# A change to a kernel

A Trainium2 kernel in raw Bass. Each change is traced through the code before it is run; then its result is given, and at the end why.

## The inputs

The reference program's inputs, by name, type and shape:

~~~text
L0_attn_x: float32 [1, 2048, 128]
L0_attn_Wq: float32 [128, 128]
L0_attn_bq: float32 [128]
L0_attn_Wk: float32 [128, 128]
L0_attn_Wv: float32 [128, 128]
L0_attn_bv: float32 [128]
L0_attn_Wo: float32 [128, 128]
L0_attn_bo: float32 [128]
L0_attn_lna_w: float32 [128]
L0_attn_lnb_w: float32 [128]
L0_attn_lnc_w: float32 [8]
L0_attn_lnd_w: float32 [8]
L0_attn_lq_w: float32 [8, 8]
L0_attn_lq_b: float32 [8]
L0_attn_lk_w: float32 [8, 8]
L0_attn_lk_b: float32 [8]
L0_attn_lv_w: float32 [8, 8]
L0_attn_lv_b: float32 [8]
L0_attn_threshold: float32 []
L0_attn_temp_base: float32 []
L0_attn_factor: float32 []
L0_ffn_router_w: float32 [8, 128]
L0_ffn_w_fc: float32 [8, 128, 512]
L0_ffn_b_fc: float32 [8, 512]
L0_ffn_w_proj: float32 [8, 512, 128]
L0_ffn_b_proj: float32 [8, 128]
L0_c: float32 [1, 128]
L0_wmod: float32 [128, 768]
L1_attn_W_in: float32 [64, 128]
L1_attn_W_out: float32 [128, 64]
L1_attn_log_decay: float32 [32]
L1_attn_frequencies: float32 [32]
L1_ffn_Wr: float32 [128, 8]
L1_ffn_br: float32 [8]
L1_ffn_ln_g: float32 [128]
L1_ffn_ln_b: float32 [128]
L1_ffn_W1: float32 [8, 128, 512]
L1_ffn_b1: float32 [8, 512]
L1_ffn_W2: float32 [8, 512, 128]
L1_ffn_b2: float32 [8, 128]
L1_c: float32 [1, 128]
L1_wmod: float32 [128, 768]
~~~

## The kernel

This version passes the check below. Parts that the changes do not touch are left out, as marked.

~~~python
from contextlib import ExitStack
import numpy as np
import concourse.bass as bass
from concourse import mybir
F32 = mybir.dt.float32
BF16 = mybir.dt.bfloat16
I32 = mybir.dt.int32
U32 = mybir.dt.uint32
ALU = mybir.AluOpType
ACT = mybir.ActivationFunctionType
AX = mybir.AxisListType
P = 128
# ... lines 13 to 43 left out
GROUPS = {"far": (NA, NT, 2), "near": (0, NA, 2)}
# ... lines 45 to 83 left out
def build_adaln(nc, A, out, rows0, rows1, back):
    ctx = ExitStack()
    with ctx:
# ... lines 87 to 89 left out
        def sem(name):
            if name not in sems:
                sems[name] = ctx.enter_context(nc.semaphore(name))
            return sems[name]
# ... lines 94 to 107 left out
        ident = sb("ident", [P, P])
# ... lines 109 to 111 left out
        before = sb("before", [P, P], BF16)
# ... lines 113 to 185 left out
        keep = {g: sb(f"keep_{g}", [P, NE, hi - lo]) for g, (lo, hi, _) in GROUPS.items()}
# ... lines 187 to 237 left out
        ps = ctx.enter_context(nc.psum_tensor("ps", [P, 8, 512], F32))
# ... lines 239 to 253 left out
        RANKS_AT = [(0, P), (1, 0)]
        TOTALS_AT = (5, 0)
        def ranks(b):
            lo, hi = BATCHES[b]
            bank, at = RANKS_AT[b]
            return ps[:, bank, at:at + (hi - lo) * NE].rearrange("p (j e) -> p j e", e=NE)
# ... lines 260 to 264 left out
        STEP_AT = [(3, 0), (0, 0), (1, 0), (2, 0), (3, 3 * D)]
        def stepped(c, lo, hi):
            bank, at = STEP_AT[c]
            at += (lo - STEPS[c][0]) * D
            return ps[:, bank, at:at + (hi - lo) * D]
        TURN1F = [(4, 0), (5, 0), (6, 0), (7, 0), (3, 0)]
        def turned1f(c):
            lo, hi = STEPS[c]
            bank, at = TURN1F[c]
            return ps[:, bank, at:at + (hi - lo) * D]
# ... lines 275 to 296 left out
        def _(sp):
# ... lines 298 to 369 left out
            def second_tiles():
# ... lines 371 to 375 left out
                sp.wait_ge(sem("placed"), 3)
                for t in range(RING):
                    at[t] = sp.value_load(src_tile[0:1, t:t + 1], min_val=0, max_val=SPARE)
                sp.wait_ge(sem("scattered_all"), 16 * NT)
# ... lines 380 to 395 left out
        def _(pool):
            pool.memset(ident[:], 0.0).then_inc(sem("p_fill"), 1)
# ... lines 398 to 404 left out
            pool.affine_select(out=ident[:], in_=ident[:], compare_op=ALU.not_equal, fill=1.0, base=0,
# ... lines 406 to 447 left out
            for g, (lo, hi, _) in GROUPS.items():
# ... lines 449 to 608 left out
            for c, (lo, hi) in enumerate(STEPS):
                pool.wait_ge(sem("placed"), BATCH_OF[c] + 1)
# ... lines 611 to 620 left out
        def _(act):
# ... lines 622 to 648 left out
            def turned(g, bank, n):
                return psb[:, bank, 0:2 * NATT].rearrange("p (a n) -> p a n", a=2)[:, :, 0:n]
# ... lines 651 to 657 left out
            def spread_gate(k, j):
                return act.activation(gate_matrix(k, j), ident[:], ACT.Copy, scale=gate[:, k, j:j + 1])
# ... lines 660 to 694 left out
            def router_rows(g):
                lo, hi, _ = GROUPS[g]
# ... lines 697 to 703 left out
            def gap_exp(g):
                lo, hi, _ = GROUPS[g]
# ... lines 706 to 762 left out
                    nonlinear(0, t)
            experts(0)
            gap_exp("near")
            act.wait_ge(sem("gates_near"), 1)
            for k in range(2):
                for j in range(NA):
                    ins = spread_gate(k, j)
            ins.then_inc(sem("gates_spread"), 1)
            def in_own_bank(j):
                return in_bank(j, j + 1)
            def bank_rows(b):
                act.wait_ge(sem("scaled_a"), b + 1)
                normalise(xn, BANKS[b], in_own_bank, SLOT_OF.get, "rows1a")
            def turned_a(b):
                act.wait_ge(sem("turned1"), b + 1)
                act.activation(hT[:, 512 * b:512 * b + 512], ps[:, 4 + b % 2, :], ACT.Identity, scale=modcol[1][:, CA:CA + 1],
                               bias=modcol[1][:, SA:SA + 1]).then_inc(sem("hT1"), 1)
            bank_rows(0)
            bank_rows(1)
            turned_a(0)
            bank_rows(2)
            for b in range(1, 4):
                turned_a(b)
            def keep(lo, hi, o):
                return act.copy(x[:, lo:hi, :], o.rearrange("p (j c) -> p j c", c=D))
            keep(NT - 1, NT, in_bank(NT - 1, NT))
            keep(0, NA, in_bank(0, NA)).then_inc(sem("x_kept"), 1)
            for tiles in BANKS[:3]:
                keep(tiles[0], tiles[0] + 4, in_bank(tiles[0], tiles[0] + 4)).then_inc(sem("x_kept"), 1)
                if tiles is BANKS[0]:
                    act.wait_ge(sem("modes_read"), 4)
                    act.copy(ps[:, 7, 0:1], decay[:, 1:2]).then_inc(sem("row_placed"), 1)
            def own(j):
                return j
            def step_rows(c):
                act.wait_ge(sem("scaled_1"), min(c + 1, 4))
                normalise(y0, range(*STEPS[c]), lambda j: stepped(c, j, j + 1), own, "rows1f")
            def keep_x(c):
                lo, hi = STEPS[c]
                keep(lo, hi, stepped(c, lo, hi)).then_inc(sem("x_kept"), 1)
            def modulated(c):
                lo, hi = STEPS[c]
                act.wait_ge(sem("turned1"), 4 + c + 1)
                act.activation(hT[:, lo * P:hi * P], turned1f(c), ACT.Identity, scale=modcol[1][:, CB:CB + 1],
                               bias=modcol[1][:, SB:SB + 1]).then_inc(sem("hT1"), 1)
            def step_sent(c):
                lo, hi = STEPS[c]
                if c == 0:
                    act.wait_ge(sem("scaled_2"), 1)
                else:
                    act.wait_ge(sem("scaled_late"), min(c, 3))
                bank, at = TURN1F[c]
                normalise(xn, range(lo, hi), lambda j: ps[:, bank, at + (j - lo) * D:at + (j - lo + 1) * D], own, "rows_all")
            def gate_exp(b):
                lo, hi = BATCHES[b]
                act.wait_ge(sem("lg_shifted"), b + 1)
                act.activation(lg[:, lo:hi, :], lg2[:, lo:hi, :], ACT.Exp).then_inc(sem("lg_exp"), 1)
            step_rows(0)
            keep_x(0)
            modulated(0)
            step_rows(1)
            keep_x(1)
            modulated(1)
            step_sent(0)
            step_rows(2)
            gate_exp(0)
            keep_x(2)
            modulated(2)
            step_rows(3)
            step_rows(4)
            step_sent(1)
            modulated(3)
            modulated(4)
            step_sent(2)
            gate_exp(1)
            keep_x(3)
            keep_x(4)
            step_sent(3)
            step_sent(4)
            act.copy(ps[:, 6, 0:D], modrow[1][:, GB, :]).then_inc(sem("row_placed"), 1)
# ... lines 843 to 848 stand in the diff
            pe.wait_ge(sem("ld_rows"), 16 * 9)
            pe.transpose(ps[:, 0, 0:NROW], rows[:], ident[0:NROW, 0:NROW]).then_inc(sem("setup_turned"), 1)
            pe.wait_ge(sem("pick_set"), 2)
# ... lines 852 to 857 stand in the diff
                                   start=True, stop=True)
                return mm
            pe.wait_ge(sem("ld_wmod0"), 16)
            pe.wait_ge(sem("silu_set"), 1)
            pe.matmul(ps[:, 3, 0:256], siluw[:, 0, :], wmod[:, 0, 0:256], start=True, stop=True).then_inc(sem("mod_first"), 1)
            pe.wait_ge(sem("ld_wnat"), 64)
            pe.transpose(ps[:, 1, 3 * D:4 * D], wnat[:, 3, :], ident[:])
            pe.wait_ge(sem("bd_set"), 1)
            for k in range(3):
                mm = pe.matmul(ps[:, 1, k * D:(k + 1) * D], wnat[:, k, :], bd[:, k, :, :].rearrange("p h o -> p (h o)"), start=True, stop=True)
            mm.then_inc(sem("w_mapped"), 1)
            pe.matmul(ps[:, 4, :], siluw[:, 0, :], wmod[:, 0, 256:768], start=True, stop=True)
            modulation_cols(0, 5).then_inc(sem("mod_made"), 1)
            pe.wait_ge(sem("n2"), 1)
            for j in range(NA):
                mm = pe.transpose(ps[:, 0, j * P:(j + 1) * P], ahn[:, j, :], ident[:])
            mm.then_inc(sem("t_n2"), 1)
            pe.wait_ge(sem("n2T"), 1)
            pe.wait_ge(sem("wT_set"), 4)
            pe.wait_ge(sem("mod_read"), 2)
            pe.wait_ge(sem("bias_set"), 2)
            for k, bank, bias in ((1, 4, None), (0, 7, 0), (2, 5, 1)):
                for j in range(NA):
                    o = ps[:, bank, j * D:(j + 1) * D]
                    mm = pe.matmul(o, n2T[:, j * P:(j + 1) * P], wT[:, k, :], start=True, stop=bias is None)
                    if bias is not None:
                        mm = pe.matmul(o, bias_b[:, bias, :], bd[:, k, :, :].rearrange("p h o -> p (h o)"), start=False, stop=True)
                mm.then_inc(sem("projected"), 1)
            pe.wait_ge(sem("ld_wmod1"), 16)
            pe.wait_ge(sem("mod_read"), 3)
            pe.matmul(ps[:, 1, :], siluw[:, 1, :], wmod[:, 1, 0:512], start=True, stop=True)
            modulation_cols(1, 3)
            pe.matmul(ps[:, 2, 0:256], siluw[:, 1, :], wmod[:, 1, 512:768], start=True, stop=True).then_inc(sem("mod_made"), 1)
            pe.wait_ge(sem("recur_rows"), 2)
            pe.wait_ge(sem("ld_recur"), 16 * 16)
            pe.transpose(ps[:, 0, 0:D], win_n[:], ident[:])
            pe.transpose(ps[:, 0, D:2 * D], wo_n[:, 0, :], ident[:])
            pe.transpose(ps[:, 0, 2 * D:3 * D], wo_n[:, 1, :], ident[:])
            nb = NE * NB
            pe.transpose(ps[:, 0, 3 * D:3 * D + nb], b_inr[:, 0, :], ident[0:nb, 0:nb])
            pe.transpose(ps[:, 0, 3 * D + nb:3 * D + 2 * nb], b_inr[:, 1, :], ident[0:nb, 0:nb]).then_inc(sem("t_recur"), 1)
            pe.wait_ge(sem("late_read"), 7)
            def turn_group(g, bank, nj, name):
                for a in range(2):
                    for j in range(nj):
                        at = j * HEADS + 4 * g + 2 * a
                        mm = pe.transpose(psb[:, bank, a * NATT + j * P:a * NATT + (j + 1) * P],
                                          stack[:, at:at + 2, :].rearrange("p h s -> p (h s)"), identb[:])
                mm.then_inc(sem(name), 1)
            pe.wait_ge(sem("k_stack"), 1)
            for g in range(4):
                turn_group(g, g, NA, "kstackT")
            def attend(it):
                nj, nw = -(-WINDOWS[it] // P), WINDOWS[it]
                H0, G0, C0 = HEADS * it, 4 * it, 7 * it
                def turn(g):
                    turn_group(g, 6 + g % 2, nj, "stackT")
                def half(t, h):
                    return t[STK * (h % 2):STK * (h % 2) + STK, h // 2, :]
                def scores(lo, hi):
                    for h in range(lo, hi):
                        b = h % 2
                        pe.wait_ge(sem("max_free"), H0 + h + 1)
                        for j in range(nj):
                            mm = pe.matmul(ps[:, 3 * b + j, 0:nw], half(qs, h)[:, j * P:(j + 1) * P], half(ks, h)[:, 0:nw], start=True, stop=True)
                        mm.then_inc(sem("s_ready"), 1)
                def turn_maxima(g, copied):
                    pe.wait_ge(sem("qs_act"), C0 + copied)
                    pe.wait_ge(sem("max_stack"), G0 + g + 1)
                    turn(g)
                def scores_t(lo, hi):
                    for h in range(lo, hi):
                        b = h % 2
                        if h < 2:
                            pe.wait_ge(sem("max_free"), H0 + HEADS + 1 + h)
                        else:
                            pe.wait_ge(sem("probs_ready"), H0 + h - 1)
                        if h % 4 == 0:
                            pe.wait_ge(sem("qs_act"), C0 + 4 + h // 4)
                        for j in range(nj):
                            mm = pe.matmul(ps[:, 3 * b + j, 0:nw], half(ks, h)[:, j * P:(j + 1) * P], half(qs, h)[:, 0:nw], start=True, stop=True)
                        mm.then_inc(sem("st_ready"), 1)
                def weigh_one(g, q, jk):
                    h = 4 * g + q
                    return pe.matmul(ps[OROW * q:OROW * q + HD + 1, 6 + g % 2, 0:nw], vpx[:, jk, h, :], probs[h % NPROBS][:, jk, 0:nw],
                                     start=(jk == 0), stop=(jk == nj - 1))
                def weigh_four(g, jk):
                    if jk == 0:
                        if g < 2:
                            pe.wait_ge(sem("qs_act"), C0 + 6 + g)
                        else:
                            pe.wait_ge(sem("o_taken"), G0 + g - 1)
                        if it == 1 and g == 1:
                            pe.wait_ge(sem("counts_read"), 1)
                        pe.wait_ge(sem("probs_ready"), H0 + 4 * g + 4)
                    for q in range(4):
                        mm = weigh_one(g, q, jk)
                    if jk == nj - 1:
                        mm.then_inc(sem("weighed"), 1)
                def turn_out(g):
                    pe.wait_ge(sem("o_taken"), G0 + g + 1)
                    for j in range(nj):
                        mm = pe.matmul(ps[:, j, 4 * OW * g:4 * OW * (g + 1)], oT[:, g, j * P:(j + 1) * P],
                                       omap[:].rearrange("p h c -> p (h c)"), start=True, stop=True)
                    return mm
                pe.wait_ge(sem("q_stack"), it + 1)
                turn(0)
                if it:
                    pe.wait_ge(sem("asum"), it)
                    pe.matmul(ps[:, 3, 0:1], ones[:], asum[:], start=True, stop=True).then_inc(sem("change"), 1)
                turn(1)
                pe.wait_ge(sem("qs_first"), it + 1)
                if it == 0:
                    pe.wait_ge(sem("values"), 1)
                    pe.wait_ge(sem("ks_act"), 4)
                else:
                    pe.wait_ge(sem("ks_set"), 2 * it - 1)
                scores(0, 1)
                if it == 1:
                    pe.wait_ge(sem("lg_read"), 1)
                    pe.wait_ge(sem("ks_masked"), 2)
                scores(1, 2)
                turn(2)
                scores(2, 4)
                pe.wait_ge(sem("qs_act"), C0 + 1)
                turn(3)
                if it:
                    pe.wait_ge(sem("ks_set"), 2 * it)
                scores(4, 8)
                turn_maxima(0, 2)
                scores(8, 12)
                turn_maxima(1, 3)
                scores(12, 16)
                turn_maxima(2, 4)
                scores_t(0, 2)
                turn_maxima(3, 5)
                scores_t(2, 6)
                for g in range(3):
                    weigh_four(g, 0)
                    scores_t(4 * g + 6, 4 * g + 7)
                    weigh_four(g, 1)
                    scores_t(4 * g + 7, 4 * g + 8)
                    if nj == 3:
                        weigh_four(g, 2)
                    if it == 1 and g == 0:
                        count("far")
                    if g < 2:
                        scores_t(4 * g + 8, 4 * g + 10)
                pe.wait_ge(sem("probs_ready"), H0 + HEADS - 1)
                turn_out(0)
                turn_out(1)
                for jk in range(nj):
                    weigh_four(3, jk)
                turn_out(2)
                turn_out(3).then_inc(sem("o_turned"), 1)
            def router_far():
                lo, hi, _ = GROUPS["far"]
                pe.wait_ge(sem("rows_far"), 1)
                steps = -(-(hi - lo) // 4)
                def turn(q):
                    if q >= 2:
                        pe.wait_ge(sem("hT"), q - 1)
                    for j in range(4 * q, min(4 * q + 4, hi - lo)):
                        mm = pe.transpose(ps[:, TURN_BANK["far"] + q % 2, (j % 4) * P:(j % 4 + 1) * P], xn[:, lo + j, :], ident[:])
                    mm.then_inc(sem("turned"), 1)
                turn(0)
                for q in range(steps):
                    if q + 1 < steps:
                        turn(q + 1)
                    pe.wait_ge(sem("hT"), q + 1)
                    for j in range(4 * q, min(4 * q + 4, hi - lo)):
                        mm = pe.matmul(ps[:, LOGIT_AT["far"][0], j * NE:(j + 1) * NE], hTr[:, q % 2, (j % 4) * P:(j % 4 + 1) * P],
                                       cols[:, ROW_ROUTER:NROW], start=True, stop=True)
                    mm.then_inc(sem("hT_used"), 1)
            def near_turned():
                pe.wait_ge(sem("rows_dve"), 1)
                for j in range(NA):
                    mm = pe.transpose(ps[:, TURN_BANK["near"], j * P:(j + 1) * P], xn[:, j, :], ident[:])
                mm.then_inc(sem("turned"), 1)
            def near_logits():
                pe.wait_ge(sem("hT"), QUADS["near"] + 1)
                for j in range(NA):
                    mm = pe.matmul(ps[:, LOGIT_AT["near"][0], j * NE:(j + 1) * NE], n2T[:, j * P:(j + 1) * P],
                                   cols[:, ROW_ROUTER:NROW], start=True, stop=True)
                mm.then_inc(sem("hT_used"), 1)
            def count(g):
                lo, hi, _ = GROUPS[g]
                pe.wait_ge(sem("chosen"), NTH[g])
                ch = chosen[:, lo:hi, :].rearrange("p j e -> p (j e)")
                m = (hi - lo) * NE
                (b0, at0), (b1, at1) = COUNT_AT[g]
                pe.matmul(ps[:, b0, at0:at0 + m], before[:], ch, start=True, stop=True)
                pe.matmul(ps[:, b1, at1:at1 + m], onesb[:], ch, start=True, stop=True).then_inc(sem("counts"), 1)
            attend(0)
# ... lines 1052 to 1061 stand in the diff
            mm.then_inc(sem("att_made"), 1)
            def experts(l):
                T = NTILE[l]
                regs = [pe.alloc_register(f"pe_expert{l}_{c}") for c in range(RING + 2)]
                def ids(first, n):
                    pe.reg_load(regs[0:n], eid[0:1, bass.ds(first, n)])
                    return [pe.snap(r, min_val=0, max_val=NE - 1) for r in regs[0:n]]
                def turn_x(k, c):
                    pe.wait_ge(sem(f"xs_loaded{c % RING}"), 16 * (k + (c // RING + 1 + earlier(l, c % RING))))
                    pe.transpose(ps[:, 4 + c % 2, 0:P], xs[:, c % RING, :], ident[:]).then_inc(sem("xs_used"), 1)
                def up(k, c):
                    t = RING * k + c
                    pe.wait_ge(sem("xsT_ready"), t + 1 + tiles_before(l))
                    pe.wait_ge(sem("w_ready"), t + 1 + tiles_before(l))
                    b = h_bank(l, t)
                    if b is not None:
                        if t >= 2:
                            pe.wait_ge(sem("hb_ready"), t - 1)
                    elif not isinstance(t, int) or t >= RING:
                        pe.wait_ge(sem("hb_ready"), t - (RING - 1) + tiles_before(l))
                    if b is None:
                        b = c % RING
                    for n in range(NB):
                        mm = pe.matmul(ps[:, b, n * P:(n + 1) * P], w_ring[c % RING][:, n * P:(n + 1) * P], xsT[:, c % 2, :],
                                       start=True, stop=True)
                    mm.then_inc(sem("h_ready"), 1)
                def down(k, c, e):
                    t = RING * k + c
                    pe.wait_ge(sem("hg_ready"), t + 1 + tiles_before(l))
                    if not isinstance(t, int) or t >= 2:
                        pe.wait_ge(sem("ys_biased"), t - 1 + tiles_before(l))
                    for n in range(NB):
                        mm = pe.matmul(ps[:, 6 + c % 2, 0:D], hg[:, c % RING, n * P:(n + 1) * P],
                                       w_out[:, bass.ds(e * NB + n, 1), :], start=(n == 0), stop=(n == NB - 1))
                    mm.then_inc(sem("o_ready"), 1)
                pe.wait_ge(sem(("slots_far", "placed")[l]), (1, 3)[l])
                pe.wait_ge(sem(f"ld_experts{l}"), 48)
                pe.wait_ge(sem("out_gated"), 3 * (l + 1))
                turn_x(0, 0)
                turn_x(0, 1)
                for t in range(PRO[l]):
                    up(0, t)
                    turn_x(0, t + 2)
                    if t % RING == 2:
                        e = ids(t - 2, RING)
                    if t >= 2:
                        down(0, t - 2, e[(t - 2) % RING])
                    if l == 0:
                        if t == 1:
                            near_turned()
                        if t == 2:
                            near_logits()
                        if t == 4:
                            count("near")
                if l == 0:
                    pe.wait_ge(sem("hb_ready"), PRO[0])
                    pe.wait_ge(sem("near_experts"), 1)
                rounds = (T - 2) // RING
                with pe.Fori(PRO[l] // RING, rounds) as k:
                    e = ids(RING * k - 2, RING)
                    for c in range(RING):
                        up(k, c)
                        turn_x(k, c + 2)
                        down(k, c - 2, e[c])
                first = RING * rounds
                e = ids(first - 2, T - first + 2)
                for t in range(first, T + 2):
                    if t < T:
                        up(0, t)
                    if t + 2 < T:
                        turn_x(0, t + 2)
                    down(0, t - 2, e[t - first])
            experts(0)
            def place_x(o, lo, hi):
                pe.matmul(o, ident[:], x[:, lo:hi, :], start=True, stop=False)
            def add_experts(tiles):
                for j in tiles:
                    pe.matmul(in_bank(j, j + 1), gate_matrix(0, j), y0[:, j, :], start=False, stop=False)
                    mm = pe.matmul(in_bank(j, j + 1), gate_matrix(1, j), y1[:, j, :], start=False, stop=(j == tiles[-1]))
                return mm
            def turn_a(b):
# ... lines 1143 to 1145 left out
                for i, j in enumerate(BANKS[b]):
                    mm = pe.transpose(ps[:, 4 + b % 2, i * P:(i + 1) * P], xn[:, j, :], ident[:])
# ... lines 1148 to 1183 left out
                    pe.wait_ge(sem("x_kept"), 5)
                    place_x(stepped(c, *STEPS[c]), *STEPS[c])
                pe.wait_ge(sem("rotated_back"), c + 1)
                for t in range(*STEPS[c]):
                    o = stepped(c, t, t + 1)
                    pe.matmul(o, y0f[:, t * P:(t + 1) * P], wox[:], start=False, stop=False)
                    mm = pe.matmul(o, hT[:, t * P:(t + 1) * P], woy[:], start=False, stop=(t == STEPS[c][1] - 1))
                mm.then_inc(sem("modes"), 1)
            def turn_f(c):
                pe.wait_ge(sem("rows1f"), c + 1)
                lo, hi = STEPS[c]
                for j in range(lo, hi):
                    mm = pe.transpose(turned1f(c)[:, (j - lo) * D:(j - lo + 1) * D], y0[:, j, :], ident[:])
                mm.then_inc(sem("turned1"), 1)
            def turn_back(c):
                pe.wait_ge(sem("hT1"), 4 + c + 1)
                if c == 4:
                    pe.wait_ge(sem("x_kept"), 9)
                lo, hi = STEPS[c]
                for j in range(lo, hi):
                    mm = pe.transpose(turned1f(c)[:, (j - lo) * D:(j - lo + 1) * D], hT[:, j * P:(j + 1) * P], ident[:])
                mm.then_inc(sem("turned_back"), 1)
            def logits(b, c):
                lo, hi = BATCHES[b]
                first, last = STEPS[c]
                if first == lo:
                    pe.matmul(ps[:, 0, 0:(hi - lo) * NE], ones[0:1, :], br_row[0:1, :].unsqueeze(1).to_broadcast([1, hi - lo, NE]),
                              start=True, stop=False)
                pe.wait_ge(sem("hT1"), 4 + c + 1)
                for j in range(first, last):
                    mm = pe.matmul(ps[:, 0, (j - lo) * NE:(j - lo + 1) * NE], hT[:, j * P:(j + 1) * P], wrl[:], start=False, stop=(j == hi - 1))
                if last == hi:
                    mm.then_inc(sem("logits1"), 1)
            def picked(j, n):
                return chosen[:, j, :].unsqueeze(1).to_broadcast([P, n, NE])
            def regions(b):
                lo, hi = BATCHES[b]
                pe.matmul(ranks(b), onesb[:], region[:].unsqueeze(1).to_broadcast([P, hi - lo, NE]), start=True, stop=False)
                for j in range(lo):
                    pe.matmul(ranks(b), onesb[:], picked(j, hi - lo), start=False, stop=False)
            def rank(b):
                lo, hi = BATCHES[b]
                pe.wait_ge(sem("chosen"), 3 + b)
                for j in range(lo, hi - 1):
                    pe.matmul(ranks(b)[:, j + 1 - lo:hi - lo, :], onesb[:], picked(j, hi - 1 - j), start=False, stop=False)
                pe.matmul(ranks(b), before[:], chosen[:, lo:hi, :], start=False, stop=True).then_inc(sem("ranked"), 1)
            def totals(lo, hi):
                bank, at = TOTALS_AT
                for j in range(lo, hi):
                    mm = pe.matmul(ps[:, bank, at:at + NE], onesb[:], chosen[:, j, :], start=(j == 0), stop=(j == NT - 1))
                return mm
            pe.wait_ge(sem("ld_scalars"), 16 * 5)
            modes_out(0)
            modes_out(1)
            turn_f(0)
            modes_out(2)
            turn_back(0)
            modes_out(3)
            turn_f(1)
            modes_out(4)
            pe.wait_ge(sem("x_kept"), 6)
            logits(0, 0)
            turn_back(1)
            logits(0, 1)
            pe.wait_ge(sem("chosen"), 3)
            regions(0)
            rank(0)
            turn_f(2)
            turn_back(2)
            pe.wait_ge(sem("placed"), 1)
            logits(1, 2)
            turn_f(3)
            turn_f(4)
            pe.wait_ge(sem("x_kept"), 7)
            regions(1)
            logits(1, 3)
            logits(1, 4)
            turn_back(3)
            pe.wait_ge(sem("rows_all"), 2)
            totals(0, BATCHES[1][0])
# ... lines 1264 to 1269 stand in the diff
            steps = [0]
            def then(ins):
                steps[0] += 1
                ins.then_inc(sem("v_step"), 1)
                v.wait_ge(sem("v_step"), steps[0])
            def signal(ins, name, value):
                ins.then_inc(sem(name), 1)
                v.wait_ge(sem(name), value)
            def rsqrt(src, dst, n):
                yv, a = rs_y[:, 0:n], rs_a[:, 0:n]
                then(v.tensor_scalar(yv.bitcast(I32), src.bitcast(I32), -0.5, RSQRT_MAGIC, ALU.mult, ALU.add))
                then(v.scalar_tensor_tensor(out=a, in0=yv, scalar=-1.0, in1=yv, op0=ALU.mult, op1=ALU.mult))
                then(v.tensor_tensor(a, a, src, ALU.mult))
                then(v.scalar_tensor_tensor(out=yv, in0=a, scalar=RSQRT_A, in1=yv, op0=ALU.add, op1=ALU.mult))
                then(v.scalar_tensor_tensor(out=a, in0=yv, scalar=RSQRT_G, in1=yv, op0=ALU.mult, op1=ALU.mult))
                then(v.tensor_tensor(a, a, src, ALU.mult))
                then(v.scalar_tensor_tensor(out=a, in0=a, scalar=RSQRT_B, in1=a, op0=ALU.add, op1=ALU.mult))
                then(v.scalar_tensor_tensor(out=dst, in0=a, scalar=RSQRT_C, in1=yv, op0=ALU.add, op1=ALU.mult))
            def row_sums(src, lo, hi):
                for j in range(lo, hi):
                    ins = v.bn_stats(stats[:, j, :], src[:, j, :])
                then(ins)
                for j in range(lo, hi):
                    ins = v.bn_aggr(mv[:, j, :], stats[:, j, :])
                then(ins)
            def row_scales(lo, hi):
                then(v.tensor_scalar(rs_v[:, 0:hi - lo], mv[:, lo:hi, 1], LN_EPS, None, ALU.add))
                rsqrt(rs_v[:, 0:hi - lo], rstd[:, lo:hi], hi - lo)
            def for_scalar(lo, hi, done, value):
                signal(v.scalar_tensor_tensor(out=nmr[:, lo:hi], in0=mv[:, lo:hi, 0], scalar=-1.0, in1=rstd[:, lo:hi], op0=ALU.mult, op1=ALU.mult), done, value)
            def layernorm(src, dst, lo, hi, done=None):
                row_sums(src, lo, hi)
                row_scales(lo, hi)
                for j in range(lo, hi):
                    ins = v.tensor_scalar(dst[:, j, :], src[:, j, :], mv[:, j, 0:1], rstd[:, j:j + 1], ALU.subtract, ALU.mult)
                if done:
                    signal(ins, done, 1)
                else:
                    then(ins)
            def rowwise(ap, n):
                return ap.unsqueeze(1).to_broadcast([P, n, D])
            then(v.memset(onesb[:], 1.0))
            then(v.memset(ps[:, 6:8, :], 0.0))
            v.wait_ge(sem("ld_x_attn"), 16)
            row_sums(x, 0, NA)
            v.wait_ge(sem("setup_turned"), 1)
            then(v.tensor_scalar(lT[:, 0:2 * HD], ps[0:HD, 2, 64:64 + 2 * HD], QK_SCALE, None, ALU.mult))
            v.tensor_copy(lT[:, 2 * HD:3 * HD], ps[0:HD, 2, 64 + 2 * HD:64 + 3 * HD])
            qk = lT[:, 0:2 * HD].rearrange("d (k o) -> d k o", k=2)
            then(v.tensor_reduce(lmean[0:HD, :], qk, AX.X, ALU.add))
            v.scalar_tensor_tensor(out=qk, in0=lmean[0:HD, :].unsqueeze(2).to_broadcast([HD, 2, HD]), scalar=-1.0 / HD, in1=qk,
                                   op0=ALU.mult, op1=ALU.add).then_inc(sem("lT_set"), 1)
            row_scales(0, NA)
            for j in range(NA):
                ins = v.tensor_scalar(xn[:, j, :], x[:, j, :], mv[:, j, 0:1], rstd[:, j:j + 1], ALU.subtract, ALU.mult)
            then(ins)
            v.wait_ge(sem("cols_set"), 2)
            then(v.tensor_scalar(silu[:, 1, :], silu[:, 0, :], 1.0, None, ALU.add))
            then(v.reciprocal(silu[:, 1, :], silu[:, 1, :]))
            then(v.tensor_tensor(silu[:, 2, :], silu[:, 1, :], cols[:, 0:2], ALU.mult))
            for l in range(2):
                ins = v.tensor_scalar(siluw[:, l, :], ones[:], silu[:, 2, l:l + 1], None, ALU.mult)
            ins.then_inc(sem("silu_set"), 1)
            then(v.tensor_copy(identb[:], ident[:]))
            v.wait_ge(sem("block_set"), 3)
            v.wait_ge(sem("setup_turned"), 3)
            for k in range(3):
                v.tensor_tensor(bd[:, k, :, :], blockm[:], ps[:, 2, k * HD:(k + 1) * HD].unsqueeze(1).to_broadcast([P, HEADS, HD]), ALU.mult)
            signal(v.scalar_tensor_tensor(out=omap[:, :, HD + 1:OW], in0=ps[:, 2, 3 * HD:4 * HD].unsqueeze(1).to_broadcast([P, 4, HD]), scalar=1.0 / QK_SCALE,
                                            in1=block4[:], op0=ALU.mult, op1=ALU.mult), "bd_set", 1)
            v.wait_ge(sem("ld_small"), 16 * 5)
            then(v.tensor_reduce(lmean[:], small[:, 0:2, :], AX.X, ALU.add))
            then(v.scalar_tensor_tensor(out=small[:, 0:2, :], in0=lmean[:].unsqueeze(2).to_broadcast([P, 2, HD]), scalar=-1.0 / HD, in1=small[:, 0:2, :],
                                        op0=ALU.mult, op1=ALU.add))
            then(v.tensor_tensor(small[:, 4, :], small[:, 3, :], small[:, 4, :], ALU.mult))
            v.wait_ge(sem("mod_first"), 1)
            then(v.scalar_tensor_tensor(out=ah[:], in0=rowwise(ps[:, 3, CA * D:(CA + 1) * D], NA), scalar=1.0, in1=xn[:, 0:NA, :], op0=ALU.add, op1=ALU.mult))
            then(v.tensor_tensor(ah[:], ah[:], rowwise(ps[:, 3, SA * D:(SA + 1) * D], NA), ALU.add))
            layernorm(ah, ahn, 0, NA, "n2")
            v.wait_ge(sem("t_n2"), 1)
# ... lines 1350 to 1359 left out
            def gate_weights(l):
                v.wait_ge(sem(f"ld_experts{l}"), 48)
                gb = ps[:, 6, 0:D].unsqueeze(1) if l else modrow[l][:, GB, :].unsqueeze(1)
                if l:
                    v.wait_ge(sem("row_placed"), 2)
                for h in range(2):
                    s = slice(NE * NB // 2 * h, NE * NB // 2 * (h + 1))
                    v.tensor_tensor(w_out[:, s, :], w_out[:, s, :], gb.to_broadcast([P, NE * NB // 2, D]), ALU.mult).then_inc(sem("out_gated"), 1)
                v.tensor_tensor(b_out[:], b_out[:], gb.to_broadcast([P, NE, D]), ALU.mult).then_inc(sem("out_gated"), 1)
            def grouped(t, nj):
                return t[:, 0:nj * HEADS, :]
            def each(ap8, nj):
                return ap8.unsqueeze(1).to_broadcast([P, nj * HEADS, HD])
            def per(ap, nj):
                return ap[:, 0:nj * HEADS].unsqueeze(2).to_broadcast([P, nj * HEADS, HD])
# ... lines 1375 to 1402 left out
            def from_bank(bank, bias, dst):
                return v.tensor_tensor(dst, by_group(ps[:, bank, 0:NATT]), each(small[:, bias, :], NA), ALU.add)
# ... lines 1405 to 1415 left out
            def lowest(lgt, m, dst, lo, hi):
                n = hi - lo
                bc = lambda t: t.unsqueeze(2).to_broadcast([P, n, NE])
# ... lines 1419 to 1421 left out
                then(v.tensor_tensor(c, c, e_rank[:].unsqueeze(1).to_broadcast([P, n, NE]), ALU.mult))
# ... lines 1423 to 1457 left out
            def per_tile(ap, n):
                return ap.unsqueeze(2).to_broadcast([P, NE, n])
            def running(dst, src, start):
                then(v.tensor_tensor_scan(dst, ones[:, 0:NE], src, start, ALU.mult, ALU.add))
            def plan_far():
                n, inc, tot, cmp_t = row_sizes("far")
                rows_of = inc[:, :, n - 1]
                then(v.scalar_tensor_tensor(out=cmp_t, in0=step128[:, 0:n].unsqueeze(1).to_broadcast([P, NE, n]), scalar=float(P),
# ... lines 1466 to 1477 left out
            def plan_near():
# ... lines 1479 to 1481 left out
                then(v.tensor_tensor(cmp_t, per_tile(base[:], n), step128[:, 0:n].unsqueeze(1).to_broadcast([P, NE, n]), ALU.is_gt))
# ... lines 1483 to 1489 left out
            def place(g):
# ... lines 1491 to 1494 left out
                by_row = lambda t: t[:].unsqueeze(1).to_broadcast([P, n, NE])
# ... lines 1496 to 1508 left out
            def tile_experts(t0, t1, n):
                T = t1 - t0
                c = (cmp_e if n == NE else cmp_n)[:, 0:T * n].rearrange("p (t n) -> p t n", n=n)
                then(v.tensor_tensor(c, tidx[:, t0:t1].unsqueeze(2).to_broadcast([P, T, n]), bound[:, 0:n].unsqueeze(1).to_broadcast([P, T, n]), ALU.is_ge))
                if n > NE:
                    then(v.tensor_tensor(c, c, bound_w[:].unsqueeze(1).to_broadcast([P, T, n]), ALU.mult))
# ... lines 1515 to 1529 left out
            def weights_of(it):
# ... lines 1531 to 1535 left out
                then(v.tensor_tensor(d3, d3, rowm[:, 0:nj].unsqueeze(2).to_broadcast([P, nj, HEADS]), ALU.mult))
                return d3.unsqueeze(3).to_broadcast([P, nj, HEADS, HD])
# ... lines 1538 to 1562 left out
            def mask_keys(it, lo, hi):
                nw = WINDOWS[it]
                for p0 in (0, STK):
                    ins = v.tensor_scalar(ks[p0:p0 + 1, lo:hi, WMIN:nw], kidx[p0:p0 + 1, WMIN:nw].unsqueeze(1).to_broadcast([1, hi - lo, nw - WMIN]),
# ... lines 1567 to 1671 left out
            def experts(l):
                T = NTILE[l]
                regs = [v.alloc_register(f"v_expert{l}_{c}") for c in range(2 * RING)]
# ... lines 1675 to 1686 left out
                def bias_up(k, c):
# ... lines 1688 to 1691 left out
                    v.tensor_tensor(hb[:, c % 2, :].rearrange("p (b t) -> p b t", b=NB), ps[:, c % RING if h_bank(l, t) is None else h_bank(l, t), :].rearrange("p (b t) -> p b t", b=NB),
                                    b_in[:, l, bass.ds(expert_of(c), 1), :].rearrange("p e b -> p (e b)").unsqueeze(2).to_broadcast([P, NB, P]), ALU.add
# ... lines 1694 to 1789 left out
            def scan(c):
# ... lines 1791 to 1797 left out
                then(v.tensor_tensor_scan(z, held.to_broadcast([P, b - a]), rx[:, a:b], carry, ALU.mult, ALU.add))
# ... lines 1799 to 1808 left out
            def choose_one(b):
                lo, hi = BATCHES[b]
                n = hi - lo
                bc = lambda t: t.unsqueeze(2).to_broadcast([P, n, NE])
# ... lines 1813 to 1817 left out
                then(v.scalar_tensor_tensor(out=c, in0=l, scalar=0.0, in1=e_rank[:].unsqueeze(1).to_broadcast([P, n, NE]), op0=ALU.is_equal, op1=ALU.mult))
                then(v.tensor_reduce(posf[:, lo:hi], c, AX.X, ALU.max))
                signal(v.tensor_tensor(chosen[:, lo:hi, :], c, bc(posf[:, lo:hi]), ALU.is_equal), "chosen", 3 + b)
            def place_one(b):
# ... lines 1822 to 1825 left out
                signal(v.tensor_copy(posu[:, 0, lo:hi], posf[:, lo:hi]), "placed", b + 1)
# ... lines 1827 to 1831 left out
            def plan_tiles():
                bank, at = TOTALS_AT
                v.wait_ge(sem("ranked"), 3)
                c = cmp_f[:].rearrange("p (e j) -> p e j", e=NE)
                then(v.tensor_tensor(c, ps[:, bank, at:at + NE].unsqueeze(2).to_broadcast([P, NE, NT]),
                                     step128[:].unsqueeze(1).to_broadcast([P, NE, NT]), ALU.is_gt))
# ... lines 1838 to 1842 left out
                then(v.tensor_tensor(c, c, slack[:].unsqueeze(1).to_broadcast([P, T1, NE]), ALU.mult))
                then(v.tensor_reduce(srcf[:, 0:T1], c, AX.X, ALU.add))
                then(v.tensor_tensor(srcf[:, 0:T1], srcf[:, 0:T1], tidx[:, 0:T1], ALU.add))
                signal(v.tensor_scalar(src_tile[:, 0:T1], srcf[:, 0:T1], float(SPARE), None, ALU.min), "placed", 3)
# ... lines 1847 to 1894 left out
~~~

## The check

Each version is built for the chip and then run in the instruction-level simulator with its race detector on. The run must end, and the outputs must be finite and agree with the reference within bounds. A version can fail by a data race, a semaphore race, a deadlock, NaN or inf, wrong values, a read of memory that it has not written, or a refusal by the build. The simulator fills memory that was never written with NaN and refuses most reads of bytes that still belong to an earlier tile.

## Change 1, to the kernel above

~~~diff
--- before.py
+++ after.py
@@ -843,6 +843,9 @@
             experts(1)
         @block.tensor
         def _(pe):
+            def stir(bank, times, n=512):
+                for _ in range(times):
+                    pe.matmul(ps[:, bank, 0:n], ident[:], ident[:].unsqueeze(1).to_broadcast([P, n // P, P]), start=True, stop=True)
             pe.wait_ge(sem("ident_set"), 1)
             pe.wait_ge(sem("ld_lmaps"), 48)
             pe.transpose(ps[0:HD, 2, 64:64 + 3 * HD], ln[:], ident[0:3 * HD, 0:3 * HD]).then_inc(sem("setup_turned"), 1)
@@ -852,6 +855,7 @@
             pe.wait_ge(sem("lT_set"), 1)
             pe.matmul(ps[:, 2, 0:3 * HD], pick[:], lT[:], start=True, stop=True)
             pe.matmul(ps[:, 2, 3 * HD:4 * HD], pick4[:].rearrange("d a r -> d (a r)"), lT[:, 0:HD], start=True, stop=True).then_inc(sem("setup_turned"), 1)
+            stir(4, 2)
             def modulation_cols(l, bank):
                 for c in range(6):
                     mm = pe.matmul(ps[:, bank, c:c + 1], wmod[:, l, c * D:(c + 1) * D], silu[:, 2, l:l + 1],
@@ -1052,10 +1056,12 @@
             router_far()
             attend(1)
             attend(2)
+            stir(3, 2)
             pe.wait_ge(sem("att_done"), 1)
             for j in range(NA):
                 mm = pe.transpose(ps[:, 5, j * P:(j + 1) * P], att[2][:, j, :], ident[:])
             mm.then_inc(sem("att_made"), 1)
+            stir(3, 1, 256)
             pe.wait_ge(sem("attT_copied"), 1)
             for j in range(NA):
                 mm = pe.matmul(ps[:, 7, j * D:(j + 1) * D], n2T[:, j * P:(j + 1) * P], wT[:, 3, :], start=True, stop=True)
@@ -1264,6 +1270,8 @@
             rank(1)
             totals(BATCHES[1][0], NT).then_inc(sem("ranked"), 1)
             turn_back(4)
+            pe.wait_ge(sem("placed"), 3)
+            stir(1, 7)
             experts(1)
         @block.vector
         def _(v):
~~~

### Trace

1. The diff, hunk by hunk.
 - Hunk 1 defines `stir(bank, times, n=512)`: matmuls of `ident` by a broadcast `ident` into `ps[:, bank, 0:n]`, with no increment.
 - Hunk 2 adds `stir(4, 2)` after the second `setup_turned` increment that follows `lT_set`.
 - Hunk 3 adds `stir(3, 2)` after `attend(2)` and `stir(3, 1, 256)` after `att_made`.
 - Hunk 4 adds `pe.wait_ge(sem("placed"), 3)` and `stir(1, 7)` before `experts(1)`.

2. Operands. For n=512 the moving operand is `[P, 4, P]` with step 0 in the middle, 512 columns against 512 outputs. For n=256 it is `[P, 2, P]`. All is fp32, and 512 fp32 is one 2 KiB bank, the limit the Trainium skill's PSUM page gives for one matmul. Partitions come from dim 0 only. `place_x` already pairs `ident[:]` with a 3-D moving operand, and `regions` uses a zero-step one. The build has no printed ground to refuse it.

3. Are the bytes of `ident` set? `pe.wait_ge(sem("ident_set"), 1)` precedes the first PE instruction, and every stir comes later on that queue. The increment itself is in left-out lines, but the printed transposes rely on the same wait. Later printed users (`spread_gate`, transposes) only read `ident`.

4. `stir(4, 2)`: does another engine hold bank 4 here? At this point the printed PSUM users are banks 0 and 2 (PE and their readers) and `v.memset(ps[:, 6:8, :], 0.0)`. The next bank 4 writer is PE itself, `pe.matmul(ps[:, 4, :], ..., wmod[:, 0, 256:768], start=True, ...)`, which overwrites all 512 columns and signals only through `mod_made`. The Trainium skill's TensorE page says matmuls complete in program order, so the stir output is gone before any reader is released.

5. `stir(3, 2)`: might ACT or DVE still read bank 3? In `attend`, odd heads use `3 * b + j` with b=1, so banks 3, 4 and 5. The last occupant is head 15 of `scores_t`. After it, `weigh_four(3, 0)` waits `probs_ready` at H0 + 4*3 + 4; with H0=32 that is 48, all sixteen heads of the third round. The code uses that count as the release of a score bank: `scores_t` for head h waits H0 + h - 1, the count covering head h-2, before overwriting. Hence head 15's bank is free at 48.

6. Other holders of bank 3 then: `change` in `ps[:, 3, 0:1]` is written at the start of a round and overwritten by head 1's scores in the same round, so its reader is already past. The far router's turned rows are guarded by `hT` in `router_far`. `turn_out` writes banks 0 to nj-1, at most 2, so DVE reading the result does not touch bank 3.

7. `stir(3, 1, 256)`: between it and the first stir PE wrote bank 5 only, and nothing is signalled to a reader of bank 3. Afterwards the projection goes to bank 7 and `experts(0)` writes its banks on PE with `start=True`. No accumulation group is open in bank 3, so cleared `has_written` bits harm nothing.

8. The added `placed` wait: can it starve? Increments are `place_one(0)`, `place_one(1)` and `plan_tiles`, values 1, 2, 3. `plan_tiles` needs `ranked` at 3: `rank(0)`, `rank(1)`, and the final `totals`, all issued before the wait. `turn_back(4)` is issued before it too. `experts(1)` begins with the same wait, `("slots_far", "placed")[l]` at 3, so nothing PE owes earlier is delayed. It is a monotone count with no clear.

9. `stir(1, 7)`: bank 1 held `stepped(2)` and then `ranks(1)`. `regions(1)` already rewrote it after `x_kept` 7, past `keep_x(2)`, and `step_rows(2)` precedes that on ACT. Does DVE still read `ranks(1)`? `place_one(1)` signals 2, and `signal` makes DVE wait for each value; `plan_tiles` reaching 3 comes after it, since reversed order could never satisfy its own wait for 3. At 3 the rank reads are over.

10. Does anyone read bank 1 later? ACT's `step_sent` uses `TURN1F` banks 4, 5, 6, 7, 3; `gate_weights(1)` reads bank 6; `plan_tiles` reads bank 5. `experts(1)` rewrites bank 1 with `start=True` on PE before `h_ready`. Seven overwrites of one bank by one engine land in issue order.

11. Forecast: no fault stands. The riskiest new access is `stir(1, 7)` over the ranks bank, closed by `placed` at 3; next is `stir(3, 2)`, closed by `probs_ready` at 48. Left-out ACT and DVE lines leave a small remainder.

Verdict before the run: it passes the check (chance of passing: 93 in 100).

### Result

The version passed the check. It also gave the right result on a Trainium2 chip.

## Why change 1 passed

A near version failed with a semaphore race:

~~~text
SemaphoreRace: PE (I-4398) waits for semaphore $132 scattered_all >= 160, which can be met by Pool (I-1466) (incremented it to 16), Pool (I-1469) (incremented it to 32), Pool (I-1472) (incremented it to 48), Pool (I-1479) (incremented it to 64), Pool (I-1482) (incremented it to 80), Pool (I-1485) (incremented it to 96), Pool (I-1488) (incremented it to 112), Pool (I-1495) (incremented it to 128), Pool (I-1498) (incremented it to 144), Pool (I-1501) (incremented it to 160) and also by Pool (I-1469) (incremented it to 32), Pool (I-1472) (incremented it to 48), Pool (I-1479) (incremented it to 64), Pool (I-1482) (incremented it to 80), Pool (I-1485) (incremented it to 96), Pool (I-1488) (increm [cut]
~~~

From that version to this one:

~~~diff
--- before.py
+++ after.py
@@ -912,5 +912,4 @@
             for g in range(4):
                 turn_group(g, g, NA, "kstackT")
-            stir(4, 5)
             def attend(it):
                 nj, nw = -(-WINDOWS[it] // P), WINDOWS[it]
@@ -924,6 +923,4 @@
                         b = h % 2
                         pe.wait_ge(sem("max_free"), H0 + h + 1)
-                        if h % 2 == 0 and h:
-                            stir(3 * b, 1, 256)
                         for j in range(nj):
                             mm = pe.matmul(ps[:, 3 * b + j, 0:nw], half(qs, h)[:, j * P:(j + 1) * P], half(ks, h)[:, 0:nw], start=True, stop=True)
@@ -1058,7 +1055,5 @@
             attend(0)
             router_far()
-            stir(4, 2)
             attend(1)
-            stir(4, 9)
             attend(2)
             stir(3, 2)
@@ -1276,5 +1271,5 @@
             totals(BATCHES[1][0], NT).then_inc(sem("ranked"), 1)
             turn_back(4)
-            pe.wait_ge(sem("scattered_all"), 16 * 10)
+            pe.wait_ge(sem("placed"), 3)
             stir(1, 7)
             experts(1)
~~~

The easiest place to break was the new wait before `stir(1, 7)`. `pe.wait_ge(sem("placed"), 3)` holds because the printed increments of `placed` are DVE's alone. `signal` makes DVE wait for each value before it goes on, so only one set of increments gives 3. `plan_tiles` waits for `ranked` at 3, and PE issues all three of those increments earlier, so the wait ends. `place_one(1)` signals 2 before that, so the ranks in bank 1 should be read by then; its reading lines are left out.

The near version had `pe.wait_ge(sem("scattered_all"), 16 * 10)` in that place. Its message names two sets for 160: ten Pool increments from I-1466 to I-1501, and another that leaves out I-1466. More than ten scatters therefore raise that semaphore, and 160 does not say which have landed. The passing SP wait asks for `16 * NT`. The rule comes from the message: a wait must not be met by different increments. The Trainium skill's DMA page agrees that an intermediate value does not tell which bytes have landed.

The other stirs removed in between are not named by the message.

The trace in hindsight. The forecast was right. Steps 8 and 9 decided it: one ordered chain of `placed` increments, reached after the ranks are read.

Step 1 is false in "the second `setup_turned` increment that follows `lT_set`": one increment follows `lT_set`, the third in all, as `v.wait_ge(sem("setup_turned"), 3)` fits.

The recounts hold: `probs_ready` 32 + 12 + 4 = 48, and `x_kept` 7 is `keep_x(2)` after four, five and six.

Step 6 placed the far router's turned rows through `TURN_BANK`, which is left out; steps 5 and 9 rested on unseen readers of `probs_ready` and the ranks; step 10 on `h_bank` and `RING`. The simulator pass settles those orders for the checker, and the chip run gave the right result.

To carry over. When a wait is added in front of filler matmuls, check that a single set of increments can reach its value: a partial count of several DMAs on one semaphore can be met in different ways, while a count that one engine raises and waits for step by step cannot.
